# A change to a kernel

A Trainium2 kernel in raw Bass. Each change is traced through the code before it is run; then its result is given, and at the end why.

## The inputs

The reference program's inputs, by name, type and shape:

~~~text
x: float32 [2, 1024, 2048]
ctx_4096: float32 [2, 2048, 2048]
g_xattn: float32 [1]
g_ffn: float32 [1]
L0_xattn_x1_scale: float32 [1]
L0_xattn_x1_zp: float32 [1]
L0_xattn_x2_scale: float32 [1]
L0_xattn_x2_zp: float32 [1]
L0_ffn_U: float32 [2048, 512]
L0_ffn_S: float32 [512]
L0_ffn_V: float32 [2048, 512]
~~~

## The kernel

This version passes the check below. Parts that the changes do not touch are left out, as marked.

~~~python
import concourse.bass as bass
from concourse import mybir
from contextlib import ExitStack
def gated_block_program(nc, x, ctx_in, params, U_t, S, V, out):
    f32, bf16, f16 = mybir.dt.float32, mybir.dt.bfloat16, mybir.dt.float16
    i32, u8 = mybir.dt.int32, mybir.dt.uint8
    ALU, ACT, AX = mybir.AluOpType, mybir.ActivationFunctionType, mybir.AxisListType
    P = 128
    NB, SEQ, D = x.shape
    RANK = V.shape[1]
    KT = D // P
    RT = RANK // P
    W = 512
    HW = 1024
    NQ = D // W
    TB = SEQ // P
    NT = NB * TB
    CK = 2
    CQ = KT // CK
    CB = NQ * CQ
    R = 4
    G = 3
    NST = 10
    CG = 4
    GW = P // CG
    H_PE = (5, 6, 7)
    X_PE = TB - 1
    NU8 = 8
    EPS = 1e-5
    MAGIC = 1.5 * 2.0 ** 23
    XS = 2.0 ** 9
    WS = 2.0 ** 14
    HS = 2.0 ** -15
    x_rows = x.rearrange("b s d -> (b s) d")
    out_rows = out.rearrange("b s d -> (b s) d")
    ctx_k = ctx_in.rearrange("b (k p) n -> b p k n", p=P)
    V_k = V.rearrange("(k p) r -> p k r", p=P)
    U_r = U_t.rearrange("(r p) o -> p r o", p=P)
    es = ExitStack()
    with es:
        def sb(name, shape, dt):
            return es.enter_context(nc.sbuf_tensor(name, shape, dt))
        def sem(name):
            return es.enter_context(nc.semaphore(name))
        q2 = sb("q2", [P, NQ, KT, W], bf16)
        v_hl = sb("v_hl", [P, KT, 2, W], f16)
        u_hl = sb("u_hl", [P, NQ, RT, 2, W], f16)
        ring = sb("ring", [P, R, D], f32)
        corr = sb("corr", [P, D], f32)
        qn = sb("qn", [P, D], bf16)
        qT = sb("qT", [P, 2, KT, P], bf16)
        xn = sb("xn", [P, HW], f32)
        xs = sb("xs", [P, 2, 2, HW], f16)
        xT = sb("xT", [P, 2, 2, KT // 2, P], f16)
        hbuf = sb("hbuf", [P, 2, 2 * RT, P], f16)
        stage = sb("stage", [P, 2, CK, W], f32)
        u8r = sb("u8r", [P, NU8, CK * W], u8)
        ident_b = sb("ident_b", [P, P], bf16)
        ones_f = sb("ones_f", [P, P], f32)
        ones_b = sb("ones_b", [P, P], bf16)
        par = sb("par", [P, 6 + RT], f32)
        const = sb("const", [P, 24], f32)
        st1 = sb("st1", [P, NQ, 6], f32)
        st2 = sb("st2", [P, R, NQ, 6], f32)
        ln1 = sb("ln1", [P, 2, 10], f32)
        ln2 = sb("ln2", [P, 2, 10], f32)
        r1p = sb("r1p", [P, R, NQ], f32)
        bvec = sb("bvec", [P, R, 2], f32)
        ssq = sb("ssq", [P, 8 + 2 * NQ], f32)
        wsc = sb("wsc", [P, 4, 1 + NQ], f32)
        us_scale = sb("us_scale", [P, NQ, RT], f32)
        cy = sb("cy", [P, NQ], f32)
        bank = [es.enter_context(nc.psum_tensor(f"bank{i}", [P, W], f32)) for i in range(8)]
        hs, hT = hbuf[:, 0, :, :], hbuf[:, 1, :, :]
        x_u8 = qn[:, HW:D].bitcast(u8)
        s_all = corr[:, 3 * W:3 * W + RANK]
        v_raw = u_hl[:, :, :, :, :].rearrange("p n r a w -> p (n r) (a w)").bitcast(f32)
        junk = hT.rearrange("p k w -> p (k w)").bitcast(bf16)
        flat2 = lambda a: a.rearrange("p a w -> p (a w)")
        v_room = v_hl[:, :, :, :].rearrange("p k a w -> p k (a w)").bitcast(f32)
        q2_room = q2[:, :, :, :].rearrange("p n k w -> p n (k w)").bitcast(f32)\
            .rearrange("p n (s a w) -> p n s a w", s=4, a=CK)
        stages = [v_room[:, CK * i:CK * i + CK, :] for i in range(8)] + [stage[:, i, :, :] for i in range(2)]
        xT_q = lambda g: xT[:, g, :, :, :].rearrange("p a k w -> p (a k) w").bitcast(bf16)
        q_in = {0: qT[:, 1, :, :], 1: xT_q(0), 2: xT_q(1)}
        qT_of = lambda t: q_in[t] if t < G else qT[:, (t + 1) % 2, :, :]
        hT_of = lambda u: hT if u < NT - 1 else qT[:, 1, 0:2 * RT, :].bitcast(f16)
        u_homes = [(qn[:, :].bitcast(f32), flat2(qT[:, 1, :, :]).bitcast(f32)),
                   (flat2(v_raw[:, 3 * NQ:3 * NQ + 2, :]), flat2(v_raw[:, 3 * NQ + 2:KT, :])),
                   (flat2(stage[:, 0, :, :]), flat2(stage[:, 1, :, :])),
                   (flat2(u8r[:, 0:4, :]).bitcast(f32), flat2(u8r[:, 4:8, :]).bitcast(f32))]
        u_half = lambda n, i: u_homes[n][i]
        u_raw = lambda n, r: u_homes[n][r // 2][:, r % 2 * W:(r % 2 + 1) * W]
        (C_R1, C_R2, C_C1, C_C2, C_NC1, C_NC2, _, C_F2, C_TG1, C_TG2, C_AF1, C_AF2, C_A, C_AFF,
         C_SMAX, C_SMIN, C_TV, C_EPS, C_WARM) = [const[:, i:i + 1] for i in range(19)]
        C_R, C_C, C_NC, C_F, C_TG, C_AF = [const[:, i:i + 2] for i in range(0, 12, 2)]
        P_S1, P_S2, P_Z1, P_Z2 = [par[:, i:i + 1] for i in range(4)]
        P_S, P_Z, P_G, s_col = par[:, 0:2], par[:, 2:4], par[:, 4:6], par[:, 6:6 + RT]
        par_in = sem("par_in")
        x_in = [[sem(f"x_in{i}_{n}") for n in range(NQ)] for i in range(R)]
# ... lines 101 to 113 left out
        ident_free = sem("ident_free")
        y_stored = [[sem(f"y_stored{i}_{n}") for n in range(NQ)] for i in range(R)]
        setup_ready = sem("setup_ready")
        ident_ready = sem("ident_ready")
        tanh_ready = sem("tanh_ready")
        small = sem("small")
        ratio_ready = sem("ratio_ready")
        centre_ready = sem("centre_ready")
        const_ready = sem("const_ready")
        smax_ready = sem("smax_ready")
        ctx_u8 = sem("ctx_u8")
        ctx_u8_dve = sem("ctx_u8_dve")
        ctx_u8_pool = sem("ctx_u8_pool")
        q2_pool = sem("q2_pool")
        q2_dve = sem("q2_dve")
        colsum_done = sem("colsum_done")
        parts_ready = sem("parts_ready")
        colsum_summed = sem("colsum_summed")
        corr_ready = sem("corr_ready")
        st_done = sem("st_done")
        var1_ready = sem("var1_ready")
        root1_ready = sem("root1_ready")
        var2_ready = sem("var2_ready")
        root2_ready = sem("root2_ready")
        ln2_ready = sem("ln2_ready")
        q_u8 = sem("q_u8")
        qn_ready = sem("qn_ready")
        row_ready = sem("row_ready")
        t_written = sem("t_written")
        t_read = sem("t_read")
        x1_row = sem("x1_row")
        x1_pre = sem("x1_pre")
# ... lines 146 to 154 left out
        h_lo = sem("h_lo")
        y_done = sem("y_done")
        y_ready = sem("y_ready")
        sq_done = sem("sq_done")
        norm_sum = sem("norm_sum")
# ... lines 160 to 163 left out
        split_lo = sem("split_lo")
        xt = lambda t: ring[:, t % R, :]
        xq = lambda t, n: ring[:, t % R, n * W:(n + 1) * W]
        MIXED = [(6, 0), (6, 1), (7, 0), (6, 2), (6, 3), (7, 1), (7, 2), (7, 3)]
        unit = lambda t, n: G * n + t if t < G else 6 * NQ + MIXED.index((t, n)) if t in (6, 7) else NQ * t + n
        part_count = lambda t, h=1: 2 * t + h + 1 if t < G else 2 * G + t - G + 1
        WHOLE = (27, 31)
        POOL_WHOLE = (1, 2, 3, 4, 5)
        on_dve = lambda c: c in WHOLE or CQ <= c < CB and c % 2 == 1
        act_u8 = lambda c: c + 1 - sum(i <= c for i in WHOLE + POOL_WHOLE)
        dve_count = lambda c: sum(on_dve(i) for i in range(c + 1))
        pool_count = lambda c: c + 1 - dve_count(c)
        unit_bank = lambda t, n: bank[4 * (n % 2) + t] if t < G else bank[(unit(t, n) - NQ * G) % 3]
        colsum_bank = lambda b, n: bank[4 * (n % 2) + 3] if b == 0 else bank[n]
        h_bank = lambda u: bank[3 + u % 2]
        x_dma = lambda u: u + 1 - (u > X_PE)
        x_bank = lambda g, half: bank[(2 * g + half) % 3]
        h_dma = lambda u: u + 1 - sum(v <= u for v in H_PE)
        ident_h = ident_b[:, :].bitcast(f16)
        y_bank = lambda i: bank[5 + i % 3]
        chunk = lambda c: (c // CB, c % CB // CQ, c % CQ)
        q2_chunk = lambda c: flat2(q2[:, c % CB // CQ, CK * (c % CQ):CK * (c % CQ) + CK, :])
        KORD = [[12, 13, 14, 15, 8, 9, 10, 11], [0, 1, 2, 3, 4, 5, 6, 7]]
        VORD = [k // 2 for g in KORD for k in g[::2]]
        VP = KT // 2
        GROUPS = ((0, 1), (1, NQ + 1))
        xhalf = lambda t, g: ring[:, t % R, (1 - g) * HW:(2 - g) * HW]
        S1_END = lambda t: unit(t, NQ - 1) + 1
        stage0, stage1 = stages[8:10]
        room = [q2_room[:, 3, i, :, :] for i in range(4)]
        SPOT, used = {}, {}
        for c in range(CB):
            SPOT[c] = (stages[c % NST], stage_in[c % NST], c - NST)
        pair = lambda a: a.rearrange("p (a w) -> p a w", a=CK)
        PLACES = {"stage0": (stage0, stage_in[8]), "stage1": (stage1, stage_in[9]),
                  "xn": (pair(xn[:, :]), spare_in["xn"]), "qn": (pair(qn[:, :].bitcast(f32)), spare_in["qn"]),
                  "corr0": (pair(corr[:, 0:HW]), spare_in["corr0"]), "corr1": (pair(corr[:, HW:D]), spare_in["corr1"])}
        for i in range(4):
            PLACES[f"room{i}"] = (room[i], room_in[i])
        ORDER = ["stage0", "stage1"] * 5 + ["xn", "qn", "corr0", "corr1", "stage0", "stage1", "qn", "corr0", "corr1",
# ... lines 204 to 208 left out
        XN_CHUNK = CB + ORDER.index("xn")
        QN_CHUNK, CORR_CHUNK = used["qn"], max(used["corr0"], used["corr1"])
        LANDED = {c: 16 * sum(SPOT[i][1] is SPOT[c][1] for i in range(c + 1)) for c in range(2 * CB)}
        NEXT = {SPOT[c][2]: c for c in range(CB, 2 * CB) if SPOT[c][2] is not None}
        block = es.enter_context(nc.Block())
        @block.gpsimd
        def _(pool):
            def op2(c):
                b, n, i = chunk(c)
                if c in POOL_WHOLE:
                    pool.wait_ge(SPOT[c][1], LANDED[c])
                    nc.gpsimd.tensor_scalar(u8r[:, c % NU8, :], flat2(SPOT[c][0]), C_R2, P_Z2, ALU.mult, ALU.add)\
                        .then_inc(ctx_u8_pool, 1)
                    pool.wait_ge(ctx_u8_pool, POOL_WHOLE.index(c) + 1)
                else:
                    pool.wait_ge(ctx_u8, act_u8(c))
                if c == 0:
                    pool.wait_ge(centre_ready, 1)
                if b > 0:
                    pool.wait_ge(s1_done, unit(TB * b - 1, n) + 1)
                nc.gpsimd.tensor_scalar(q2_chunk(c), u8r[:, c % NU8, :], C_NC2, 1.0, ALU.add, ALU.mult)\
                    .then_inc(q2_pool, 1)
            def pre_row(t):
                pool.wait_ge(q_u8, part_count(t))
                pool.wait_ge(row_ready, t + 1)
                nc.gpsimd.tensor_scalar(xt(t), xt(t), bvec[:, t % R, 1:2], 1.0, ALU.add, ALU.mult).then_inc(x1_row, 1)
            def pre(t, n):
                pool.wait_ge(x1_row, t + 1)
                pool.wait_ge(corr_ready, NQ * (t // TB) + n + 1)
                nc.gpsimd.tensor_tensor(xq(t, n), xq(t, n), corr[:, n * W:(n + 1) * W], ALU.add).then_inc(x1_pre, 1)
            nc.gpsimd.memset(ident_b[:, :], 0.0).then_inc(setup_ready, 1)
            nc.gpsimd.memset(ones_f[:, :], 1.0).then_inc(setup_ready, 1)
            nc.gpsimd.memset(ones_b[:, :], 1.0).then_inc(setup_ready, 1)
            nc.gpsimd.memset(C_EPS, EPS).then_inc(setup_ready, 1)
            pool.wait_ge(setup_ready, 4)
            nc.gpsimd.affine_select(out=ident_b[:, :], in_=ident_b[:, :], compare_op=ALU.not_equal, fill=1.0,
                                    base=0, pattern=[[-1, P]], channel_multiplier=1).then_inc(ident_ready, 1)
            for c in range(CQ):
                if not on_dve(c):
                    op2(c)
            for n in range(NQ - 1):
                for i, c in enumerate(range(CQ * (n + 1), CQ * (n + 2), 2)):
                    op2(c)
                    if n == 0 and i < G:
                        pre_row(i)
                for t in range(G):
                    pre(t, n)
            for t in range(G):
                pre(t, NQ - 1)
            for t in range(G, NT):
                if t == TB:
                    for c in range(CB, 2 * CB):
                        op2(c)
                if t == G:
                    pool.wait_ge(t_written, 2 * G)
                    nc.gpsimd.memset(ident_h, 0.0).then_inc(ident_free, 1)
                    pool.wait_ge(ident_free, 1)
                    nc.gpsimd.affine_select(out=ident_h, in_=ident_h, compare_op=ALU.not_equal, fill=1.0, base=0,
                                            pattern=[[-1, P]], channel_multiplier=1).then_inc(ident_ready, 1)
                if t not in (6, 7):
# ... lines 269 to 277 left out
        def _(sp):
            def load_x(t, n):
                if t >= R:
                    sp.wait_ge(y_stored[t % R][n], 16 * (t // R))
                sp.dma_start(xq(t, n), x_rows[t * P:(t + 1) * P, n * W:(n + 1) * W]).then_inc(x_in[t % R][n], 16)
            def load_chunk(c):
                b, n, i = chunk(c)
                if c >= NST and c - NST in WHOLE:
                    sp.wait_ge(ctx_u8_dve, WHOLE.index(c - NST) + 1)
                elif c >= NST and c - NST in POOL_WHOLE:
                    sp.wait_ge(ctx_u8_pool, POOL_WHOLE.index(c - NST) + 1)
                elif c >= NST:
                    sp.wait_ge(ctx_u8, act_u8(c - NST))
                sp.dma_start(SPOT[c][0], ctx_k[b, :, CK * i:CK * i + CK, n * W:(n + 1) * W]).then_inc(SPOT[c][1], 16)
            def load_v(j):
                sp.dma_start(v_raw[:, 2 * j:2 * j + 2, :], V_k[:, 2 * j:2 * j + 2, :]).then_inc(v_in[j], 16)
            def q_transpose(t):
                sp.wait_ge(qn_ready, part_count(t))
                if t > G:
                    sp.wait_ge(s1_done, S1_END(t - 2 if t > G + 1 else 0))
                sp.dma_start_transpose(qT_of(t), qn[:, :]).then_inc(qT_in, 16)
            def x_transpose_half(u, g):
                sp.wait_ge(xs_hi, 2 * u + g + 1)
                sp.wait_ge(xs_lo, 2 * u + g + 1)
                if u >= 1:
                    sp.wait_ge(mm3_half, 2 * (u - 1) + g + 1)
                else:
                    sp.wait_ge(s1_done, S1_END(G - 1))
                sp.dma_start_transpose(xT[:, g, :, :, :].rearrange("p a k w -> p (a k) w"),
                                       flat2(xs[:, g, :, :])).then_inc(xT_in[g], 16)
            def x_transpose(u):
                x_transpose_half(u, 0)
                x_transpose_half(u, 1)
            def h_transpose(u):
                sp.wait_ge(h_hi, u + 1)
                sp.wait_ge(h_lo, u + 1)
                if u == 0:
                    sp.wait_ge(sq_done, 16)
                if u == NT - 1:
                    sp.wait_ge(s1_done, S1_END(NT - 2))
                elif u >= 1:
                    sp.wait_ge(y_done, NQ * u)
                sp.dma_start_transpose(hT_of(u), hs.rearrange("p k w -> p (k w)")).then_inc(hT_in, 16)
            def store(u, n):
                sp.wait_ge(y_ready, NQ * u + n + 1)
                sp.dma_start(out_rows[u * P:(u + 1) * P, n * W:(n + 1) * W], xq(u, n)).then_inc(y_stored[u % R][n], 16)
            def turn(u, h=True, x=None, x_last=None):
                store(u, 0)
                store(u, 1)
                if x is not None:
                    x_transpose(x)
                if u + R < NT:
                    load_x(u + R, 0)
                store(u, 2)
                if h:
                    h_transpose(u + 1)
                if u + R < NT:
                    load_x(u + R, 1)
                store(u, 3)
                if x_last is not None:
                    x_transpose(x_last)
                if u + R < NT:
                    load_x(u + R, 2)
                    load_x(u + R, 3)
# ... lines 342 to 415 left out
            for n in range(NQ):
                load_x(8, n)
            turn(5, False)
            q_transpose(8)
            turn(6, False)
            q_transpose(9)
            turn(7, False)
            q_transpose(10)
            x_transpose(8)
            x_transpose(9)
            h_transpose(8)
            for u in range(TB, NT - 2):
                if u + 3 < NT:
                    q_transpose(u + 3)
                x_transpose(u + 2)
                turn(u)
            h_transpose(NT - 1)
            turn(NT - 2, False)
            turn(NT - 1, False)
            for i in range(R):
                for n in range(NQ):
                    sp.wait_ge(y_stored[i][n], 16 * (NT // R))
        @block.tensor
        def _(pe):
            def q_pieces(t, h):
                if t == 2:
                    pe.wait_ge(t_read, h + 1)
                pe.wait_ge(qn_ready, part_count(t, h))
                dst = bank[4 + 2 * (t % 2) + h][:, :].bitcast(bf16)
                for k in range(8):
                    mm = nc.tensor.transpose(dst[:, k * P:(k + 1) * P], qn[:, (8 * h + k) * P:(8 * h + k + 1) * P],
                                             ident_b[:, :])
                mm.then_inc(t_written, 1)
            def need_chunk(c):
                if on_dve(c):
                    pe.wait_ge(q2_dve, dve_count(c))
                else:
                    pe.wait_ge(q2_pool, pool_count(c))
            def colsum(b, n, k0=0, k1=KT):
                if k0 == 0 and b == 0 and n >= 2:
                    pe.wait_ge(corr_ready, n - 1)
                if k0 == 0 and b > 0:
                    if n < NQ - 1:
                        pe.wait_ge(x1_ready, S1_END(TB - 1))
                    else:
                        pe.wait_ge(h_hi, TB - 1)
                        pe.wait_ge(h_lo, TB - 1)
                for k in range(k0, k1):
                    if k % CK == 0:
                        need_chunk(CB * b + CQ * n + k // CK)
                    if b == 0:
                        mm = nc.tensor.matmul(colsum_bank(b, n)[:, :], ones_b[:, :], q2[:, n, k, :],
                                              start=(k == 0), stop=(k == KT - 1))
                    else:
                        g = k % CG * GW
                        mm = nc.tensor.matmul(colsum_bank(b, n)[g:g + GW, :], ones_b[:, g:g + GW], q2[:, n, k, :],
                                              start=(k < CG), stop=(k >= KT - CG), tile_position=(0, g))
                if k1 == KT:
                    mm.then_inc(colsum_done, 1)
            def colsum_total(n):
                pe.wait_ge(parts_ready, n + 1)
                nc.tensor.matmul(colsum_bank(1, n)[:, :], ones_f[:, :], corr[:, n * W:(n + 1) * W],
                                 start=True, stop=True).then_inc(colsum_summed, 1)
            def s1_part(t, n, k0=0, k1=KT):
                i = unit(t, n)
                if k0 == 0:
                    if t < G:
                        if n == 0:
                            pe.wait_ge(t_read, 2 * t + 1)
                        if n >= 2:
                            pe.wait_ge(x1_ready, unit(t, n - 2) + 1)
                    else:
                        if n == 0:
                            pe.wait_ge(qT_in, 16 * (t - G + 1))
                        if i < NQ * G + 3:
                            pe.wait_ge(x1_ready, unit(i - NQ * G, 2) + 1)
                        else:
                            pe.wait_ge(x1_ready, i - 2)
                        if t == TB and n == 0:
                            pe.wait_ge(corr_ready, 2 * NQ - 1)
                for k in range(k0, k1):
                    if t < G and n == 0 and k == KT // 2:
                        pe.wait_ge(t_read, 2 * t + 2)
                    mm = nc.tensor.matmul(unit_bank(t, n)[:, :], qT_of(t)[:, k, :], q2[:, n, k, :],
                                          start=(k == 0), stop=(k == KT - 1))
                if k1 == KT:
                    mm.then_inc(s1_done, 1)
            def s1(t):
                for n in range(NQ):
                    s1_part(t, n)
            def mm3(u):
# ... lines 507 to 518 left out
                for g in range(2):
# ... lines 520 to 529 left out
                    for a, k in enumerate(KORD[g]):
                        if u == 0 and a % 2 == 0:
                            pe.wait_ge(split_lo, VORD.index(k // 2) + 1)
                        mm = nc.tensor.matmul(h_bank(u)[:, :], xT[:, g, 0, k % 8, :], v_hl[:, k, 1, :],
                                              start=False, stop=(g == 1 and a == 7))
                    mm.then_inc(mm3_half, 1)
            def x_pieces(g):
                pe.wait_ge(xs_hi, 2 * X_PE + g + 1)
                pe.wait_ge(xs_lo, 2 * X_PE + g + 1)
                for half in range(2):
                    if 2 * g + half < 3:
                        pe.wait_ge(x1_ready, S1_END(TB - 1) - (2, 1, 0)[2 * g + half])
                    else:
                        pe.wait_ge(xT_copied, 1)
                    dst = x_bank(g, half)[:, :].bitcast(f16)
                    for k in range(8):
                        mm = nc.tensor.transpose(dst[:, k * P:(k + 1) * P], xs[:, g, half, k * P:(k + 1) * P], ident_h)
                    mm.then_inc(xT_written, 1)
            def h_pieces(u):
                if u == H_PE[0]:
                    pe.wait_ge(ident_ready, 2)
                pe.wait_ge(h_hi, u + 1)
                pe.wait_ge(h_lo, u + 1)
                dst = h_bank(u)[:, :].bitcast(f16)
                for k in range(2 * RT):
                    mm = nc.tensor.transpose(dst[:, k * P:(k + 1) * P], hs[:, k, :], ident_h)
                mm.then_inc(hT_written, 1)
            def mm4(u):
                if u in H_PE:
# ... lines 559 to 561 left out
                for n in range(NQ):
                    i = NQ * u + n
                    if i < 2:
                        pe.wait_ge(x1_ready, unit(1 + i, NQ - 1) + 1)
                    elif i == 2:
                        pe.wait_ge(corr_ready, NQ)
                        pe.wait_ge(norm_ready, 2)
                    else:
                        pe.wait_ge(y_ready, i - 2)
                    if u == 0:
                        pe.wait_ge(split_hi, VP + RT * (n + 1))
                    if u == TB - 1 and n == 2:
                        for j in range(NQ - 1):
                            colsum_total(j)
                    t_hi, t_lo = hT_of(u)[:, 0:RT, :], hT_of(u)[:, RT:2 * RT, :]
                    for r in range(RT):
                        nc.tensor.matmul(y_bank(i)[:, :], t_hi[:, r, :], u_hl[:, n, r, 0, :], start=(r == 0), stop=False)
                        nc.tensor.matmul(y_bank(i)[:, :], t_lo[:, r, :], u_hl[:, n, r, 0, :], start=False, stop=False)
                    for r in range(RT):
                        if u == 0:
                            pe.wait_ge(split_lo, VP + RT * n + r + 1)
                        mm = nc.tensor.matmul(y_bank(i)[:, :], t_hi[:, r, :], u_hl[:, n, r, 1, :],
                                              start=False, stop=(r == RT - 1))
                    mm.then_inc(y_done, 1)
            def norm_sums(g):
                c0, c1 = 8 * g, 8 * g + 8
                pe.wait_ge(sq_done, c1)
                if g == 0:
                    pe.wait_ge(corr_ready, NQ - 1)
                    dst = bank[3][:, c0:c1]
                else:
                    pe.wait_ge(corr_ready, NQ)
                    dst = bank[7][:, c0:c1]
                nc.tensor.matmul(dst, ones_f[:, :], ssq[:, c0:c1], start=True, stop=True).then_inc(norm_sum, 1)
            pe.wait_ge(setup_ready, 4)
            pe.wait_ge(ident_ready, 1)
            colsum(0, 0, 0, CK)
# ... lines 599 to 672 left out
        def _(act):
            def op1(c):
                act.wait_ge(SPOT[c][1], LANDED[c])
                if c >= NU8 and c < CB or c >= CB + NU8:
                    if on_dve(c - NU8):
                        act.wait_ge(q2_dve, dve_count(c - NU8))
                    else:
                        act.wait_ge(q2_pool, pool_count(c - NU8))
                nc.scalar.activation(u8r[:, c % NU8, :], flat2(SPOT[c][0]), ACT.Identity,
                                     bias=P_Z2, scale=C_R2).then_inc(ctx_u8, 1)
            def refill(c):
                b, n, i = chunk(c)
                if SPOT[c][2] is not None:
                    act.wait_ge(ctx_u8, act_u8(SPOT[c][2]))
                act.dma_start(SPOT[c][0], ctx_k[b, :, CK * i:CK * i + CK, n * W:(n + 1) * W]).then_inc(SPOT[c][1], 16)
            def stream(a, b):
                for i in range(a, b):
                    op1(CB + i)
                    if CB + i in NEXT:
                        refill(NEXT[CB + i])
            def op2(t):
                if t < G:
                    for h in range(2):
                        act.wait_ge(q_u8, part_count(t, h))
                        if h == 1:
                            act.wait_ge(qn_ready, part_count(t, 0))
                        nc.scalar.activation(qn[:, h * HW:(h + 1) * HW], x_u8[:, h * HW:(h + 1) * HW], ACT.Identity,
                                             bias=C_NC1, accum_out=r1p[:, t % R, h:h + 1]).then_inc(qn_ready, 1)
                else:
                    act.wait_ge(q_u8, part_count(t))
                    if t >= R:
                        act.wait_ge(row_ready, t - R + 1)
                    nc.scalar.activation(qn[:, :], x_u8, ACT.Identity, bias=C_NC1,
                                         accum_out=r1p[:, t % R, 0:1]).then_inc(qn_ready, 1)
            def qT_half(t, h):
                act.wait_ge(t_written, 2 * t + h + 1)
                nc.scalar.activation(qT_of(t)[:, 8 * h:8 * h + 8, :].rearrange("p k w -> p (k w)"),
                                     bank[4 + 2 * (t % 2) + h][:, :].bitcast(bf16), ACT.Copy).then_inc(t_read, 1)
            def root1(t):
                act.wait_ge(var1_ready, t + 1)
                nc.scalar.activation(ln1[:, t % 2, 3:4], ln1[:, t % 2, 1:2], ACT.Sqrt, bias=C_EPS).then_inc(root1_ready, 1)
            def root2(u):
                act.wait_ge(var2_ready, u + 1)
                nc.scalar.activation(ln2[:, u % 2, 3:4], ln2[:, u % 2, 1:2], ACT.Sqrt, bias=C_EPS).then_inc(root2_ready, 1)
            def weight_root(g):
                w0, w1 = GROUPS[g]
                act.wait_ge(norm_total, g + 1)
                nc.scalar.activation(wsc[:, 1, w0:w1], wsc[:, 0, w0:w1], ACT.Sqrt).then_inc(norm_root, 1)
            def x_hi_half(u, g):
                scale, bias = ln2[:, u % 2, 8:9], ln2[:, u % 2, 9:10]
                act.wait_ge(ln2_ready, u + 1)
                if u - 1 == X_PE:
                    act.wait_ge(xT_written, 2 * g + 2)
                elif u > 0:
                    act.wait_ge(xT_in[g], 16 * x_dma(u - 1))
                nc.scalar.activation(xs[:, g, 0, :], xhalf(u, g), ACT.Identity, bias=bias, scale=scale).then_inc(xs_hi, 1)
            def x_hi(u):
                x_hi_half(u, 0)
                x_hi_half(u, 1)
            def hid_hi(u):
                act.wait_ge(mm3_half, 2 * u + 2)
                if u - 1 in H_PE:
                    act.wait_ge(hT_written, H_PE.index(u - 1) + 1)
                elif u > 0:
                    act.wait_ge(hT_in, 16 * h_dma(u - 1))
                else:
                    act.wait_ge(s1_done, S1_END(G - 1))
                nc.scalar.activation(hs[:, 0:RT, :].rearrange("p k w -> p (k w)"), h_bank(u)[:, :], ACT.Copy, scale=HS)\
                    .then_inc(h_hi, 1)
            def hT_copy(u):
                act.wait_ge(hT_written, H_PE.index(u) + 1)
                act.wait_ge(y_done, NQ * u)
                nc.scalar.activation(hT[:, :, :].rearrange("p k w -> p (k w)"), h_bank(u)[:, :].bitcast(f16), ACT.Copy)\
                    .then_inc(hT_copied, 1)
            def column_parts(n):
                act.wait_ge(colsum_done, NQ + n + 1)
                act.wait_ge(x1_pre, unit(TB - 1, n) + 1)
                if n == 0:
                    act.wait_ge(ctx_u8, act_u8(CORR_CHUNK))
                nc.scalar.activation(corr[:, n * W:(n + 1) * W], colsum_bank(1, n)[:, :], ACT.Copy,
                                     scale=1.0 / GW).then_inc(parts_ready, 1)
            def column_correction(b, n):
                if b > 0:
                    act.wait_ge(colsum_summed, n + 1)
                else:
                    act.wait_ge(colsum_done, n + 1)
                    if n == 0:
                        act.wait_ge(const_ready, 1)
                    elif n == NQ - 1:
                        act.wait_ge(smax_ready, 1)
                nc.scalar.activation(corr[:, n * W:(n + 1) * W], colsum_bank(b, n)[:, :], ACT.Identity,
                                     bias=C_AFF, scale=C_AF1).then_inc(corr_ready, 1)
            squares = [0]
            def square(i, src):
                if squares[0]:
                    act.wait_ge(sq_done, squares[0])
                squares[0] += 1
                nc.scalar.activation(junk, src, ACT.Square, accum_out=ssq[:, i:i + 1]).then_inc(sq_done, 1)
            def v_square(j):
                act.wait_ge(v_in[j], 16)
                square(j, v_raw[:, 2 * j:2 * j + 2, :].rearrange("p k w -> p (k w)"))
            def u_squares(n):
                act.wait_ge(u_in[n], 32)
                for i in range(2):
                    square(8 + 2 * n + i, u_half(n, i))
            def v_high(i):
                act.wait_ge(norm_ready, 1)
                k = slice(2 * VORD[i], 2 * VORD[i] + 2)
                if i == 0:
                    act.wait_ge(ctx_u8, act_u8(CB - 1))
                    act.wait_ge(ctx_u8_dve, len(WHOLE))
                    act.wait_ge(ctx_u8_pool, len(POOL_WHOLE))
                nc.scalar.activation(v_hl[:, k, 0, :], v_raw[:, k, :], ACT.Copy, scale=wsc[:, 3, 0:1])\
                    .then_inc(split_hi, 1)
            def u_high(n):
                act.wait_ge(norm_ready, 2)
                act.wait_ge(split_lo, VP + RT * (0, 0, 0, 2)[n])
                for r in range(RT):
                    nc.scalar.activation(u_hl[:, n, r, 0, :], u_raw(n, r), ACT.Copy, scale=us_scale[:, n, r:r + 1])\
                        .then_inc(split_hi, 1)
            for n in (0, 1):
                act.dma_start(xq(0, n), x_rows[0:P, n * W:(n + 1) * W]).then_inc(x_in[0][n], 16)
            act.wait_ge(par_in, 16)
            nc.scalar.activation(C_TG, P_G, ACT.Tanh).then_inc(tanh_ready, 1)
            act.wait_ge(setup_ready, 4)
            nc.scalar.activation(C_WARM, C_EPS, ACT.Sqrt)
            root1(0)
# ... lines 800 to 865 left out
            op2(4)
            act.wait_ge(split_lo, VP + RT * NQ)
            refill(CB)
            refill(CB + 1)
# ... lines 870 to 941 left out
        def _(dve):
            ts, stt, tt = nc.vector.tensor_scalar, nc.vector.scalar_tensor_tensor, nc.vector.tensor_tensor
            smalls = [0]
            def step(ins):
                smalls[0] += 1
                ins.then_inc(small, 1)
                dve.wait_ge(small, smalls[0])
            def early(ins):
                smalls[0] += 1
                ins.then_inc(small, 1)
            def ratios():
                dve.wait_ge(par_in, 16)
                nc.vector.reciprocal(C_R, P_S).then_inc(ratio_ready, 1)
                dve.wait_ge(ratio_ready, 1)
                step(ts(C_C, P_Z, 0.0, 255.0, ALU.max, ALU.min))
                step(ts(C_C, C_C, MAGIC, None, ALU.add))
                step(ts(C_C, C_C, MAGIC, None, ALU.subtract))
                ts(C_NC, C_C, -1.0, None, ALU.mult).then_inc(centre_ready, 1)
                dve.wait_ge(centre_ready, 1)
            def constants():
                step(tt(C_F, P_Z, C_C, ALU.subtract))
                dve.wait_ge(tanh_ready, 1)
                step(ts(C_A, C_TG1, P_S1, P_S2, ALU.mult, ALU.mult))
                step(ts(C_AF, C_F, C_A, -1.0, ALU.mult, ALU.mult))
                ts(C_AFF, C_AF1, -float(D), C_F2, ALU.mult, ALU.mult).then_inc(const_ready, 1)
                dve.wait_ge(const_ready, 1)
            def largest_s():
                dve.wait_ge(s_in, 16)
                step(nc.vector.tensor_reduce(C_SMAX, s_all, AX.X, ALU.max))
                step(nc.vector.tensor_reduce(C_SMIN, s_all, AX.X, ALU.min))
                ts(C_SMAX, C_SMIN, -1.0, C_SMAX, ALU.mult, ALU.max).then_inc(smax_ready, 1)
                dve.wait_ge(smax_ready, 1)
            def sums1(t):
                for n in range(NQ):
                    dve.wait_ge(x_in[t % R][n], 16 * (t // R + 1))
                    ins = nc.vector.bn_stats(st1[:, n, :], xq(t, n))
                ins.then_inc(st_done, 1)
            def variance1(t):
                mean, var, neg, _, half_var = [ln1[:, t % 2, i:i + 1] for i in range(5)]
                dve.wait_ge(st_done, t + 1)
                nc.vector.bn_aggr(ln1[:, t % 2, 0:2], st1[:, :, :]).then_inc(var1_ready, 1)
                dve.wait_ge(var1_ready, t + 1)
                early(ts(neg, mean, -1.0, None, ALU.mult))
                early(ts(half_var, var, EPS, -0.5, ALU.add, ALU.mult))
            def quantise(t):
                neg, root, half_var, y, ratio, a, scale, bias = [ln1[:, t % 2, i:i + 1] for i in range(2, 10)]
                dve.wait_ge(root1_ready, t + 1)
                step(nc.vector.reciprocal(y, root))
                early(ts(ratio, y, C_R1, None, ALU.mult))
                step(ts(a, half_var, y, y, ALU.mult, ALU.mult))
                step(ts(scale, a, 1.5, ratio, ALU.add, ALU.mult))
                step(ts(bias, neg, scale, P_Z1, ALU.mult, ALU.add))
                if 0 < t <= G:
                    dve.wait_ge(t_written, 2 * t)
                elif t > G:
                    dve.wait_ge(qT_in, 16 * (t - G))
                if t == R:
                    dve.wait_ge(split_lo, VP + RT)
                if t == TB:
                    dve.wait_ge(ctx_u8, act_u8(QN_CHUNK))
                if t < G:
                    for h in range(2):
                        ts(x_u8[:, h * HW:(h + 1) * HW], ring[:, t % R, h * HW:(h + 1) * HW], scale, bias,
                           ALU.mult, ALU.add).then_inc(q_u8, 1)
                else:
                    ts(x_u8, xt(t), scale, bias, ALU.mult, ALU.add).then_inc(q_u8, 1)
            def row_correction(t):
                dve.wait_ge(qn_ready, part_count(t))
                if t >= R:
                    dve.wait_ge(x1_row, t - R + 1)
                if t < G:
                    ins = ts(bvec[:, t % R, 1:2], r1p[:, t % R, 0:1], r1p[:, t % R, 1:2], C_AF2, ALU.add, ALU.mult)
                else:
                    ins = ts(bvec[:, t % R, 1:2], r1p[:, t % R, 0:1], C_AF2, None, ALU.mult)
                ins.then_inc(row_ready, 1)
            def op2(c):
                if c in WHOLE:
                    dve.wait_ge(SPOT[c][1], LANDED[c])
                    if c >= NU8:
                        dve.wait_ge(q2_dve, dve_count(c - NU8))
                    ts(u8r[:, c % NU8, :], flat2(SPOT[c][0]), C_R2, P_Z2, ALU.mult, ALU.add).then_inc(ctx_u8_dve, 1)
                    dve.wait_ge(ctx_u8_dve, WHOLE.index(c) + 1)
                else:
                    dve.wait_ge(ctx_u8, act_u8(c))
                ts(q2_chunk(c), u8r[:, c % NU8, :], C_NC2, None, ALU.add).then_inc(q2_dve, 1)
            def x1_unit(t, n):
                i = unit(t, n)
                dve.wait_ge(x1_pre, i + 1)
                dve.wait_ge(s1_done, i + 1)
                stt(xq(t, n), unit_bank(t, n)[:, :], C_A, xq(t, n), ALU.mult, ALU.add).then_inc(x1_ready, 1)
                dve.wait_ge(x1_ready, i + 1)
                nc.vector.bn_stats(st2[:, t % R, n, :], xq(t, n)).then_inc(st2_ready, 1)
            def x1_units(t, ns):
                for n in ns:
                    x1_unit(t, n)
            def variance2(u):
                mean, var, neg, _, half_var = [ln2[:, u % 2, i:i + 1] for i in range(5)]
                dve.wait_ge(st2_ready, S1_END(u))
                if u >= 2:
                    dve.wait_ge(xs_hi, 2 * (u - 1))
                nc.vector.bn_aggr(ln2[:, u % 2, 0:2], st2[:, u % R, :, :]).then_inc(var2_ready, 1)
                dve.wait_ge(var2_ready, u + 1)
                early(ts(neg, mean, -1.0, None, ALU.mult))
                early(ts(half_var, var, EPS, -0.5, ALU.add, ALU.mult))
            def scale2(u):
                neg, root, half_var, y, scaled, a, scale, bias = [ln2[:, u % 2, i:i + 1] for i in range(2, 10)]
                dve.wait_ge(root2_ready, u + 1)
                step(nc.vector.reciprocal(y, root))
                early(ts(scaled, y, XS, None, ALU.mult))
                step(ts(a, half_var, y, y, ALU.mult, ALU.mult))
                step(ts(scale, a, 1.5, scaled, ALU.add, ALU.mult))
                ts(bias, neg, scale, None, ALU.mult).then_inc(ln2_ready, 1)
            def stats2(u):
                variance2(u)
                scale2(u)
            def x_lo_half(u, g):
                mean, scale = ln2[:, u % 2, 0:1], ln2[:, u % 2, 8:9]
                if 2 * u + g > 0:
                    dve.wait_ge(xs_lo, 2 * u + g)
                if u == 6 and g == 0:
                    dve.wait_ge(ctx_u8, act_u8(XN_CHUNK))
                ts(xn[:, :], xhalf(u, g), mean, scale, ALU.subtract, ALU.mult).then_inc(xn_ready, 1)
                dve.wait_ge(xn_ready, 2 * u + g + 1)
                dve.wait_ge(xs_hi, 2 * u + g + 1)
                tt(xs[:, g, 1, :], xn[:, :], xs[:, g, 0, :], ALU.subtract).then_inc(xs_lo, 1)
            def x_lo(u):
                x_lo_half(u, 0)
                x_lo_half(u, 1)
            def xT_copy(g):
                for half in range(2):
                    dve.wait_ge(xT_written, 2 * g + half + 1)
                    dve.wait_ge(mm3_half, 2 * (X_PE - 1) + g + 1)
                    nc.vector.tensor_copy(xT[:, g, half, :, :].rearrange("p k w -> p (k w)"),
                                          x_bank(g, half)[:, :].bitcast(f16)).then_inc(xT_copied, 1)
            def hid_lo(u):
                dve.wait_ge(h_hi, u + 1)
                flat = lambda a: a.rearrange("p k w -> p (k w)")
                stt(flat(hs[:, RT:2 * RT, :]), h_bank(u)[:, :], HS, flat(hs[:, 0:RT, :]), ALU.mult, ALU.subtract)\
                    .then_inc(h_lo, 1)
            def y_unit(u, n):
                i = NQ * u + n
                dve.wait_ge(y_done, i + 1)
                stt(xq(u, n), y_bank(i)[:, :], cy[:, n:n + 1], xq(u, n), ALU.mult, ALU.add).then_inc(y_ready, 1)
            def y_units(u):
                for n in range(NQ):
                    y_unit(u, n)
            def norm_sum_up(g):
                w0, w1 = GROUPS[g]
                dve.wait_ge(norm_sum, g + 1)
                if g == 0:
                    sums = bank[3][:, 0:8]
                else:
                    sums = bank[7][:, 8:16].rearrange("p (n a) -> p n a", a=2)
                nc.vector.tensor_reduce(wsc[:, 0, w0:w1], sums, AX.X, ALU.add).then_inc(norm_total, 1)
            def norm(g):
                w0, w1 = GROUPS[g]
                root, power, scale = [wsc[:, i, w0:w1] for i in range(1, 4)]
                dve.wait_ge(norm_root, g + 1)
                step(ts(root, root, C_SMAX if g else 1.0, 1e-30, ALU.mult, ALU.max))
                step(ts(power.bitcast(i32), root.bitcast(i32), 0x7F800000, None, ALU.bitwise_and))
                step(nc.vector.reciprocal(scale, power))
                step(ts(scale, scale, WS, None, ALU.mult))
                if g == 0:
                    step(ts(C_TV, power, 1.0 / (XS * HS * WS * WS), None, ALU.mult))
                    ts(C_TV, C_TV, C_TG2, None, ALU.mult).then_inc(norm_ready, 1)
                else:
                    step(ts(cy[:, :], power, C_TV, None, ALU.mult))
                    for n in range(NQ):
                        ins = ts(us_scale[:, n, :], s_col, wsc[:, 3, 1 + n:2 + n], None, ALU.mult)
                    ins.then_inc(norm_ready, 1)
                dve.wait_ge(norm_ready, g + 1)
            def v_low(i):
                k = slice(2 * VORD[i], 2 * VORD[i] + 2)
                dve.wait_ge(split_hi, i + 1)
                stt(v_hl[:, k, 1, :], v_raw[:, k, :], wsc[:, 3, 0:1], v_hl[:, k, 0, :], ALU.mult, ALU.subtract)\
                    .then_inc(split_lo, 1)
            def u_low(n):
                for r in range(RT):
                    dve.wait_ge(split_hi, VP + RT * n + r + 1)
                    stt(u_hl[:, n, r, 1, :], u_raw(n, r), us_scale[:, n, r:r + 1], u_hl[:, n, r, 0, :],
                        ALU.mult, ALU.subtract).then_inc(split_lo, 1)
            ratios()
            sums1(0)
# ... lines 1125 to 1249 left out
            y_unit(5, 0)
            y_unit(5, 1)
            sums1(8)
            variance1(8)
            y_unit(5, 2)
            y_unit(5, 3)
            quantise(8)
            hid_lo(7)
            row_correction(8)
            y_unit(6, 0)
            y_unit(6, 1)
            sums1(9)
            variance1(9)
            y_unit(6, 2)
            y_unit(6, 3)
            quantise(9)
            y_unit(7, 0)
            y_unit(7, 1)
            row_correction(9)
            sums1(10)
            y_unit(7, 2)
            y_unit(7, 3)
            variance1(10)
            quantise(10)
            x1_unit(8, 0)
            row_correction(10)
            x1_units(8, (1, 2, 3))
            stats2(8)
            x_lo(8)
            x1_units(9, range(NQ))
            stats2(9)
            x_lo(9)
            hid_lo(8)
            x1_units(10, (0, 1))
            sums1(11)
            x1_unit(10, 2)
            for u in range(TB, NT):
                if u + 2 < NT:
                    x1_unit(u + 2, 3)
                    stats2(u + 2)
                    if u + 3 < NT:
                        variance1(u + 3)
                        quantise(u + 3)
                    x_lo(u + 2)
                    if u + 3 < NT:
                        row_correction(u + 3)
                if u + 1 < NT:
                    hid_lo(u + 1)
                y_units(u)
                if u + 3 < NT:
                    x1_units(u + 3, (0, 1))
                    if u + 4 < NT:
                        sums1(u + 4)
                    x1_unit(u + 3, 2)
_SCALARS = ['L0_xattn_x1_scale', 'L0_xattn_x2_scale', 'L0_xattn_x1_zp', 'L0_xattn_x2_zp', 'g_xattn', 'g_ffn']
_OUTS = [((2, 1024, 2048), 'float32')]
def kernel(**inputs):
# ... lines 1307 to 1312 left out
    S = _np.asarray(inputs['L0_ffn_S'])
# ... lines 1314 to 1316 left out
    for name, a in (('x', inputs['x']), ('ctx_4096', inputs['ctx_4096']), ('params', params),
# ... lines 1318 to 1320 left out
        args.append(nc.dram_tensor(f"in_{name}_dram", a.shape, _mybir.dt.from_np(a.dtype), kind="ExternalInput").ap())
    for i, (shape, dtype) in enumerate(_OUTS):
        dt = _mybir.dt.from_np(_np.dtype(dtype))
        args.append(nc.dram_tensor(f"out_{i}_dram", shape, dt, kind="ExternalOutput").ap())
# ... lines 1325 to 1328 left out
~~~

## The check

Each version is built for the chip and then run in the instruction-level simulator with its race detector on. The run must end, and the outputs must be finite and agree with the reference within bounds. A version can fail by a data race, a semaphore race, a deadlock, NaN or inf, wrong values, a read of memory that it has not written, or a refusal by the build. The simulator fills memory that was never written with NaN and refuses most reads of bytes that still belong to an earlier tile.

## Change 1, to the kernel above

~~~diff
--- before.py
+++ after.py
@@ -58,6 +58,7 @@
         ident_b = sb("ident_b", [P, P], bf16)
         ones_f = sb("ones_f", [P, P], f32)
         ones_b = sb("ones_b", [P, P], bf16)
+        ones_h = sb("ones_h", [P, P], f16)
         par = sb("par", [P, 6 + RT], f32)
         const = sb("const", [P, 24], f32)
         st1 = sb("st1", [P, NQ, 6], f32)
@@ -127,7 +128,8 @@
         q2_pool = sem("q2_pool")
         q2_dve = sem("q2_dve")
         colsum_done = sem("colsum_done")
-        parts_ready = sem("parts_ready")
+        parts_hi = sem("parts_hi")
+        parts_lo = sem("parts_lo")
         colsum_summed = sem("colsum_summed")
         corr_ready = sem("corr_ready")
         st_done = sem("st_done")
@@ -181,6 +183,8 @@
         h_dma = lambda u: u + 1 - sum(v <= u for v in H_PE)
         ident_h = ident_b[:, :].bitcast(f16)
         y_bank = lambda i: bank[5 + i % 3]
+        part_hi = lambda n: corr[:, n * W:n * W + W // 2].bitcast(f16)
+        part_lo = lambda n: corr[:, n * W + W // 2:(n + 1) * W].bitcast(f16)
         chunk = lambda c: (c // CB, c % CB // CQ, c % CQ)
         q2_chunk = lambda c: flat2(q2[:, c % CB // CQ, CK * (c % CQ):CK * (c % CQ) + CK, :])
         KORD = [[12, 13, 14, 15, 8, 9, 10, 11], [0, 1, 2, 3, 4, 5, 6, 7]]
@@ -243,6 +247,7 @@
             pool.wait_ge(setup_ready, 4)
             nc.gpsimd.affine_select(out=ident_b[:, :], in_=ident_b[:, :], compare_op=ALU.not_equal, fill=1.0,
                                     base=0, pattern=[[-1, P]], channel_multiplier=1).then_inc(ident_ready, 1)
+            nc.gpsimd.memset(ones_h[:, :], 4.0 / GW).then_inc(setup_ready, 1)
             for c in range(CQ):
                 if not on_dve(c):
                     op2(c)
@@ -319,6 +324,13 @@
                     sp.wait_ge(y_done, NQ * u)
                 sp.dma_start_transpose(hT_of(u), hs.rearrange("p k w -> p (k w)")).then_inc(hT_in, 16)
             def store(u, n):
+                if NQ * u + n == NQ * NT - 1:
+                    for h in range(2):
+                        o = n * W + h * W // 2
+                        sp.wait_ge(y_ready, NQ * NT + h)
+                        sp.dma_start(out_rows[u * P:(u + 1) * P, o:o + W // 2], ring[:, u % R, o:o + W // 2])\
+                            .then_inc(y_stored[u % R][n], 16)
+                    return
                 sp.wait_ge(y_ready, NQ * u + n + 1)
                 sp.dma_start(out_rows[u * P:(u + 1) * P, n * W:(n + 1) * W], xq(u, n)).then_inc(y_stored[u % R][n], 16)
             def turn(u, h=True, x=None, x_last=None):
@@ -434,7 +446,7 @@
             turn(NT - 1, False)
             for i in range(R):
                 for n in range(NQ):
-                    sp.wait_ge(y_stored[i][n], 16 * (NT // R))
+                    sp.wait_ge(y_stored[i][n], 16 * (NT // R + (i == R - 1 and n == NQ - 1)))
         @block.tensor
         def _(pe):
             def q_pieces(t, h):
@@ -473,9 +485,12 @@
                 if k1 == KT:
                     mm.then_inc(colsum_done, 1)
             def colsum_total(n):
-                pe.wait_ge(parts_ready, n + 1)
-                nc.tensor.matmul(colsum_bank(1, n)[:, :], ones_f[:, :], corr[:, n * W:(n + 1) * W],
-                                 start=True, stop=True).then_inc(colsum_summed, 1)
+                pe.wait_ge(setup_ready, 5)
+                pe.wait_ge(parts_hi, n + 1)
+                pe.wait_ge(parts_lo, n + 1)
+                nc.tensor.matmul(colsum_bank(1, n)[:, :], ones_h[:, :], part_hi(n), start=True, stop=False)
+                nc.tensor.matmul(colsum_bank(1, n)[:, :], ones_h[:, :], part_lo(n), start=False, stop=True)\
+                    .then_inc(colsum_summed, 1)
             def s1_part(t, n, k0=0, k1=KT):
                 i = unit(t, n)
                 if k0 == 0:
@@ -574,6 +589,19 @@
                         for j in range(NQ - 1):
                             colsum_total(j)
                     t_hi, t_lo = hT_of(u)[:, 0:RT, :], hT_of(u)[:, RT:2 * RT, :]
+                    if i == NQ * NT - 1:
+                        for h in range(2):
+                            o = h * W // 2
+                            if h == 1:
+                                pe.wait_ge(y_ready, i - 1)
+                            dst, w = y_bank(i + h)[:, o:o + W // 2], u_hl[:, n, :, :, o:o + W // 2]
+                            for r in range(RT):
+                                nc.tensor.matmul(dst, t_hi[:, r, :], w[:, r, 0, :], start=(r == 0), stop=False)
+                                nc.tensor.matmul(dst, t_lo[:, r, :], w[:, r, 0, :], start=False, stop=False)
+                            for r in range(RT):
+                                mm = nc.tensor.matmul(dst, t_hi[:, r, :], w[:, r, 1, :], start=False, stop=(r == RT - 1))
+                            mm.then_inc(y_done, 1)
+                        continue
                     for r in range(RT):
                         nc.tensor.matmul(y_bank(i)[:, :], t_hi[:, r, :], u_hl[:, n, r, 0, :], start=(r == 0), stop=False)
                         nc.tensor.matmul(y_bank(i)[:, :], t_lo[:, r, :], u_hl[:, n, r, 0, :], start=False, stop=False)
@@ -749,8 +777,7 @@
                 act.wait_ge(x1_pre, unit(TB - 1, n) + 1)
                 if n == 0:
                     act.wait_ge(ctx_u8, act_u8(CORR_CHUNK))
-                nc.scalar.activation(corr[:, n * W:(n + 1) * W], colsum_bank(1, n)[:, :], ACT.Copy,
-                                     scale=1.0 / GW).then_inc(parts_ready, 1)
+                nc.scalar.activation(part_hi(n), colsum_bank(1, n)[:, :], ACT.Copy, scale=0.25).then_inc(parts_hi, 1)
             def column_correction(b, n):
                 if b > 0:
                     act.wait_ge(colsum_summed, n + 1)
@@ -1078,8 +1105,18 @@
                 flat = lambda a: a.rearrange("p k w -> p (k w)")
                 stt(flat(hs[:, RT:2 * RT, :]), h_bank(u)[:, :], HS, flat(hs[:, 0:RT, :]), ALU.mult, ALU.subtract)\
                     .then_inc(h_lo, 1)
+            def column_low(n):
+                dve.wait_ge(parts_hi, n + 1)
+                stt(part_lo(n), colsum_bank(1, n)[:, :], 0.25, part_hi(n), ALU.mult, ALU.subtract).then_inc(parts_lo, 1)
             def y_unit(u, n):
                 i = NQ * u + n
+                if i == NQ * NT - 1:
+                    for h in range(2):
+                        o = h * W // 2
+                        dve.wait_ge(y_done, i + 1 + h)
+                        stt(xq(u, n)[:, o:o + W // 2], y_bank(i + h)[:, o:o + W // 2], cy[:, n:n + 1],
+                            xq(u, n)[:, o:o + W // 2], ALU.mult, ALU.add).then_inc(y_ready, 1)
+                    return
                 dve.wait_ge(y_done, i + 1)
                 stt(xq(u, n), y_bank(i)[:, :], cy[:, n:n + 1], xq(u, n), ALU.mult, ALU.add).then_inc(y_ready, 1)
             def y_units(u):
@@ -1262,6 +1299,9 @@
             variance1(9)
             y_unit(6, 2)
             y_unit(6, 3)
+            column_low(0)
+            column_low(1)
+            column_low(2)
             quantise(9)
             y_unit(7, 0)
             y_unit(7, 1)
@@ -1269,6 +1309,7 @@
             sums1(10)
             y_unit(7, 2)
             y_unit(7, 3)
+            column_low(3)
             variance1(10)
             quantise(10)
             x1_unit(8, 0)
~~~

### Trace

1. The hunks in order.
 - `ones_h`: new SBUF tensor [128,128] f16.
 - Semaphore `parts_ready` is replaced by `parts_hi` and `parts_lo`.
 - `part_hi(n)` and `part_lo(n)`: the two 1 KiB halves of the 2 KiB column block n of `corr`, viewed as 512 f16 each.
 - Pool: memset of `ones_h` to 4/GW, a fifth `setup_ready` increment.
 - SP `store`: the last unit is split into two DMAs on `y_stored[3][3]`. The final wait on that semaphore is raised.
 - PE `colsum_total`: one f32 matmul becomes two f16 matmuls into `bank[n]`.
 - PE `mm4`: unit 63 is split into two 256-column halves.
 - ACT `column_parts`: writes `part_hi` with scale 0.25.
 - DVE: new `column_low`. The last `y_unit` is split. Calls (0), (1), (2) sit before `quantise(9)`, and (3) before `variance1(10)`.

2. Space. NB=2, D=2048, KT=16, NQ=4, TB=8, NT=16, and W=512 fits RANK=512, so RT=4. Bytes per partition: q2 65536; v_hl, u_hl and ring 3×32768; corr 8192; qn 4096; qT 8192; xn 4096; xs 8192; xT 8192; hbuf 4096; stage 8192; u8r 8192. These make 225280. ident_b, ones_f and ones_b add 1024, and the small tensors 40+96+96+384+80+80+64+32+64+80+64+16 = 1096. The old total is 227400 and the new one 227656. The Trainium skill (SBUF) gives 224 KiB = 229376 active, so 1720 bytes remain. It also names a 16 KiB descriptor scratch. The old total already exceeds 208 KiB and was built, so that carveout cannot apply here. The growth of 256 bytes fits, small padding included.

3. `ones_h` and `setup_ready`. Pool issues four memsets, waits for 4, then issues the affine_select and the fifth memset. Can the fifth increment stand in for one of the first four at a `wait_ge(setup_ready, 4)`? No, because it is issued only after Pool's own wait for 4. `colsum_total` has `pe.wait_ge(setup_ready, 5)`, so `ones_h` is written before its read.

4. Arithmetic of the parts. In `colsum(1, n)`, row group g of 32 partitions holds the sum over k%4 == g, repeated 32 times. The old path divided by 32 and summed 128 rows. The new factor is 0.25 × 4/32 = 1/32, the same. Does f16 overflow? A group has 4×128 = 512 terms of magnitude at most 255, thus 130560, and a quarter of it is 32640, below 65504. Is precision lost? The value is an integer of 17 bits times 0.25. `part_hi` keeps 11 significant bits, and the remainder `bank*0.25 - part_hi` is a multiple of 0.25 no larger than 8, which f16 holds exactly. The products with 0.125 accumulate in fp32. The result is exact up to fp32.

5. Accumulation in `colsum_total`. The first matmul has `start=True` over all 128 rows and 512 columns of bank n, and the second has `start=False, stop=True` over the same area. Both operands of each are f16 in SBUF, and the output is one 2 KiB bank. The partial sums that start=True destroys were read by ACT (`parts_hi`) and DVE (`parts_lo`), and PE waits for n+1 on both.

6. `column_low(n)` reads `bank[n]` and `part_hi(n)`, and writes `part_lo(n)`. The input side has one PSUM tensor and one SBUF tensor, and the output is f16 in SBUF; all of it is legal. Could it race with ACT's read of the same bank? It waits `parts_hi >= n+1`, which ACT's activation increments at completion. Could it overwrite `corr` still in use? ACT's `column_parts` waits for `x1_pre` of unit (7,n) and, at n=0, for `ctx_u8` of `CORR_CHUNK`; DVE inherits both through `parts_hi`. Later, `column_correction(1, n)` overwrites the whole block after `colsum_summed >= n+1`, which the second matmul increments. PE completes matmuls in program order, so the first one is finished as well.

7. Next writers of the banks. Banks 0 to 2: `s1(8)` waits `corr_ready >= 7`, hence after correction (1,2), hence after the three low parts. Bank 3: `colsum_total(3)` waits `parts_lo >= 4`. `h_bank(8)` is bank 3, and the head of `mm3` is left out. Its old protection had to cover ACT's correction read of bank 3, and that read comes after `parts_lo` 4 through `colsum_summed`. The new DVE read ends earlier than the read already protected.

8. Deadlock, first three calls. DVE now stops before `quantise(9)` until `parts_hi` 3. What does this need? `colsum_done` 5, 6, 7 needs `x1_ready` of t=7, and q2 chunks of batch 1, which `on_dve` gives only to Pool (27 and 31 are below CB=32). Those chunks need `s1_done` of t=7 and ACT's stream. None needs `quantise(9)`. PE reaches `colsum_total(0)` in `mm4(7)` at n=2, i=30, after waiting `y_ready` 28. That count comes from `y_unit(6,3)`, which DVE issues before `column_low(0)`. Units i=28 and 29 need `y_ready` 26 and 27, also earlier. So PE does not need `y_unit(7,0)` first. `var1_ready` 10 for `root1(9)` is also earlier. The circular case left would be ACT issuing `op2(9)` before `column_parts(0..2)`; those ACT lines are left out.

9. Deadlock, fourth call. `column_low(3)` follows `y_unit(7,3)`. `colsum(1,3)` waits `h_hi` and `h_lo` 7, from u=6, which is past. The matmuls i=30 and 31 need `colsum_total(0..2)` and `y_ready` 28, 29, and `y_unit(7,0)` (i=28) gives 29. Those low parts were issued before. `x1_unit(8,0)` comes after in DVE order, and its matmul needs only `corr_ready` 7. A circle would arise if ACT ran `root1(10)` or `op2(10)` ahead of `column_parts(3)`. The printed lines do not show that order, and nothing printed makes it so.

10. The split unit. i=63: `y_bank(63)` is bank 5 and `y_bank(64)` bank 6. Half 0 waits `y_ready` 61, and unit 60 was the last reader of bank 5. Half 1 waits `y_ready >= i-1` = 62, and unit 61 was the last reader of bank 6. Unit 62 uses bank 7, so DVE and PE stay on different banks. `dst` has columns 0:256 of bank 5 and 256:512 of bank 6. Each gets a start over its own columns with r=0 and a stop at r=3. `w[:, r, 0, :]` selects hi and `w[:, r, 1, :]` lo for the same columns, matching the unsplit form.

11. Counts of the split. `y_done` reaches 64 then 65, and DVE waits `i + 1 + h` = 64, 65. It reads `y_bank(i + h)` at the same offset o. `y_ready` reaches 64 and 65, and SP waits `NQ * NT + h`. The DMAs cover columns 1536:1792 and 1792:2048, in `ring` slot 3. No other printed wait uses y_done or y_ready at 64 or above.

12. `y_stored[3][3]`: three earlier stores (u=3, 7, 11) give 48, and the last two give 80. The final wait is 16*(4+1) = 80. Two DMAs share the semaphore in flight, and the Trainium skill (DMA) warns about intermediate values; only the full total is waited for here. The last `load_x` wait on it, for t=15, is 48 and is met before either DMA is issued. This closes.

13. Weighing. No race, wrong value, or illegal operand was found. The riskiest new access is DVE's read of `bank[n]` and write of `part_lo(n)`, closed by `dve.wait_ge(parts_hi, n + 1)` and `pe.wait_ge(parts_lo, n + 1)`. The residual risk is a hang through ACT's unprinted order around `op2(9)` and `root1(10)`. The forecast is a pass.

Verdict before the run: it passes the check (chance of passing: 83 in 100).

### Result

The version passed the check. It also gave the right result on a Trainium2 chip.

## Why change 1 passed

A near version failed with a data race:

~~~text
PsumBankConflict: PSUM bank conflict (core 0): DVE READ(bank5) and the earlier PE WRITE(bank5) both use PSUM bank 5, partitions 0-31, and nothing orders them: the earlier instruction is PE instruction #2814 and engine DVE is only synchronized with PE instructions through #2802.
Prior Instruction I-4189 :  PE Matmult out=[dt.float32@bank5_set+256:[[512, 128], [1, 256]]] in=[dt.float16@u_hl_set+16128:[[16384, 128], [1, 256]], dt.float16@qT_set+2432:[[4096, 128], [1, 128]]] start_tensor_calc=False stop_tensor_calc=True tile_size=(128, 128) tile_position=(0, 0)  update:S[y_done]++1
[cut]
~~~

From that version to this one:

~~~diff
--- before.py
+++ after.py
@@ -591,6 +591,9 @@
                     t_hi, t_lo = hT_of(u)[:, 0:RT, :], hT_of(u)[:, RT:2 * RT, :]
                     if i == NQ * NT - 1:
-                        for o in (0, W // 2):
-                            dst, w = y_bank(i)[:, o:o + W // 2], u_hl[:, n, :, :, o:o + W // 2]
+                        for h in range(2):
+                            o = h * W // 2
+                            if h == 1:
+                                pe.wait_ge(y_ready, i - 1)
+                            dst, w = y_bank(i + h)[:, o:o + W // 2], u_hl[:, n, :, :, o:o + W // 2]
                             for r in range(RT):
                                 nc.tensor.matmul(dst, t_hi[:, r, :], w[:, r, 0, :], start=(r == 0), stop=False)
@@ -1112,5 +1115,5 @@
                         o = h * W // 2
                         dve.wait_ge(y_done, i + 1 + h)
-                        stt(xq(u, n)[:, o:o + W // 2], y_bank(i)[:, o:o + W // 2], cy[:, n:n + 1],
+                        stt(xq(u, n)[:, o:o + W // 2], y_bank(i + h)[:, o:o + W // 2], cy[:, n:n + 1],
                             xq(u, n)[:, o:o + W // 2], ALU.mult, ALU.add).then_inc(y_ready, 1)
                     return
~~~

The place most easily broken is the split of the last output unit, i = 63. DVE starts on the first half at `y_done` 64, while PE is still free to write the second half.

The change puts the halves in different banks through `y_bank(i + h)`: 63 gives bank 5 and 64 gives bank 6. Bank 6 was last read for unit 61, and `pe.wait_ge(y_ready, i - 1)` waits for 62, which means that units 0 to 61 have been read. Bank 5 was last read for unit 60, covered by the wait for 61.

The near version kept both halves in `y_bank(i)`, bank 5. Its message names a PE write at `bank5_set+256`, instruction #2814, while DVE was synchronized only through #2802. Instructions #2803 to #2814 are the second half's 12 matmuls, and DVE's bank 5 read is likely the first half's `stt`.

Disjoint columns do not help. The message applies the rule per bank and partition group, and the Trainium skill's PSUM page agrees: two engines on one bank and quadrant collide even at different addresses.

The f16 column-sum path is ordered by `parts_hi`, `parts_lo` and `colsum_summed`.

The trace in hindsight. Step 10 decided it: banks 5 and 6, with waits 61 and 62, keep PE and DVE apart in the split unit. Step 9 is false in "its matmul needs only `corr_ready` 7": `s1_part(8, 0)` also waits for `qT_in` 96 and `x1_ready` 30. Step 13 ranked the `column_low` access as riskiest and left out the bank split, which is where the near version failed. Steps 7, 8 and 9 rested partly on left-out PE and ACT order. The pass settles their doubts about a hang and about bank 3 in the simulator, and the chip run gave the right result. It also settles that the 227656 bytes of step 2 fit.

To carry over. When one PSUM output is split so that a second engine reads the first part while PE writes the next, check that the parts lie in different banks or different quadrants, and that PE waits for the last reader of each bank and quadrant it enters.
